# Retiming the expert feed-forward stage in a software-pipelined attention and mixture-of-experts block

A Trainium2 kernel in raw Bass, reviewed for correctness before it was run.

## The reference

~~~python
import numpy as np
import jax
import jax.numpy as jnp
def _softmax(x, axis=-1):
    return jax.nn.softmax(x, axis=axis)
def _gelu(x):
    return jax.nn.gelu(x, approximate=True)
def _silu(x):
    return jax.nn.silu(x)
def _sigmoid(x):
    return jax.nn.sigmoid(x)
def _layernorm(x, axis=-1, eps=1e-05):
    m = jnp.mean(x, axis=axis, keepdims=True)
    v = jnp.var(x, axis=axis, keepdims=True)
    return (x - m) / jnp.sqrt(v + eps)
def _scatter_add(tgt, idx, src, axis=0):
    return tgt.at[idx].add(src)
def _segment_sum(src, seg, n):
    return jax.ops.segment_sum(src, seg, n)
kernel_name = 'mk_seq_postln_d1_jaxref_r8_7b682f'
def setup_inputs(seed: int=0):
    np.random.seed(seed)
    _w = jnp.asarray
    def _L0_attn_setup():
        import jax, jax.numpy as jnp
        import numpy as np
        D_MODEL = 128
        NUM_HEADS = 16
        D_K = D_MODEL // NUM_HEADS
        ROPE_THETA = 10000.0
        def _apply_rope(t):
            S, dk = (t.shape[-2], t.shape[-1])
            inv_freq = 1.0 / ROPE_THETA ** (jnp.arange(0, dk, 2) / dk)
            angles = jnp.outer(jnp.arange(S), inv_freq)
            cos = jnp.repeat(jnp.cos(angles), 2, axis=-1).astype(t.dtype)
            sin = jnp.repeat(jnp.sin(angles), 2, axis=-1).astype(t.dtype)
            t_even = t[..., 0::2]
            t_odd = t[..., 1::2]
            t_rot = jnp.stack([-t_odd, t_even], axis=-1).reshape(t.shape)
            return t * cos + t_rot * sin
        key = jax.random.key(seed)
        kx, kq, kk, kv, ko = jax.random.split(key, 5)
        B, S = (4, 256)
        std = (2.0 / (D_MODEL + D_MODEL)) ** 0.5
        def w(k):
            return jax.random.truncated_normal(k, -3.0, 3.0, (D_MODEL, D_MODEL), jnp.float32) * std
        return {'x': jax.random.normal(kx, (B, S, D_MODEL), jnp.float32), 'Wq': w(kq), 'Wk': w(kk), 'Wv': w(kv), 'Wo': w(ko)}
    _L0_attn_in = _L0_attn_setup()
    def _L0_ffn_setup():
        import jax, jax.numpy as jnp
        import numpy as np
        D, H, E, K, S = (128, 256, 8, 2, 1)
        B, L = (4, 256)
        key = jax.random.key(seed)
        ks = jax.random.split(key, 9)
        std = 0.02
        return {'x': jax.random.normal(ks[0], (B, L, D), dtype=jnp.float32), 'router_w': jax.random.normal(ks[1], (E, D), dtype=jnp.float32) * std, 'experts_bias': jnp.zeros((E,), dtype=jnp.float32), 'w1': jax.random.normal(ks[2], (E, D, H), dtype=jnp.float32) * std, 'w3': jax.random.normal(ks[3], (E, D, H), dtype=jnp.float32) * std, 'w2': jax.random.normal(ks[4], (E, H, D), dtype=jnp.float32) * std, 'sw1': jax.random.normal(ks[5], (S, D, H), dtype=jnp.float32) * std, 'sw3': jax.random.normal(ks[6], (S, D, H), dtype=jnp.float32) * std, 'sw2': jax.random.normal(ks[7], (S, H, D), dtype=jnp.float32) * std}
    _L0_ffn_in = _L0_ffn_setup()
    _d = {'L0_attn_x': _L0_attn_in['x'], 'L0_attn_Wq': _L0_attn_in['Wq'], 'L0_attn_Wk': _L0_attn_in['Wk'], 'L0_attn_Wv': _L0_attn_in['Wv'], 'L0_attn_Wo': _L0_attn_in['Wo'], 'L0_ffn_router_w': _L0_ffn_in['router_w'], 'L0_ffn_experts_bias': _L0_ffn_in['experts_bias'], 'L0_ffn_w1': _L0_ffn_in['w1'], 'L0_ffn_w3': _L0_ffn_in['w3'], 'L0_ffn_w2': _L0_ffn_in['w2'], 'L0_ffn_sw1': _L0_ffn_in['sw1'], 'L0_ffn_sw3': _L0_ffn_in['sw3'], 'L0_ffn_sw2': _L0_ffn_in['sw2']}
    _x0 = _d['L0_attn_x']
    _d['L0_attn_x'] = jax.random.normal(jax.random.fold_in(jax.random.key(seed), 1), (8, 512, 128), dtype=_x0.dtype)
    del _x0
    return _d
def reference(L0_attn_x, L0_attn_Wq, L0_attn_Wk, L0_attn_Wv, L0_attn_Wo, L0_ffn_router_w, L0_ffn_experts_bias, L0_ffn_w1, L0_ffn_w3, L0_ffn_w2, L0_ffn_sw1, L0_ffn_sw3, L0_ffn_sw2):
    def _L0_attn_ref(x, Wq, Wk, Wv, Wo):
        import jax, jax.numpy as jnp
        import numpy as np
        D_MODEL = 128
        NUM_HEADS = 16
        D_K = D_MODEL // NUM_HEADS
        ROPE_THETA = 10000.0
        def _apply_rope(t):
            S, dk = (t.shape[-2], t.shape[-1])
            inv_freq = 1.0 / ROPE_THETA ** (jnp.arange(0, dk, 2) / dk)
            angles = jnp.outer(jnp.arange(S), inv_freq)
            cos = jnp.repeat(jnp.cos(angles), 2, axis=-1).astype(t.dtype)
            sin = jnp.repeat(jnp.sin(angles), 2, axis=-1).astype(t.dtype)
            t_even = t[..., 0::2]
            t_odd = t[..., 1::2]
            t_rot = jnp.stack([-t_odd, t_even], axis=-1).reshape(t.shape)
            return t * cos + t_rot * sin
        B, S, D = x.shape
        H, dk = (NUM_HEADS, D_K)
        q = jnp.einsum('bsi,io->bso', x, Wq).reshape(B, S, H, dk).swapaxes(1, 2)
        k = jnp.einsum('bsi,io->bso', x, Wk).reshape(B, S, H, dk).swapaxes(1, 2)
        v = jnp.einsum('bsi,io->bso', x, Wv).reshape(B, S, H, dk).swapaxes(1, 2)
        q = _apply_rope(q)
        k = _apply_rope(k)
        scores = jnp.einsum('bhqd,bhkd->bhqk', q, k) / dk ** 0.5
        causal = jnp.tril(jnp.ones((S, S), dtype=bool))
        scores = jnp.where(causal, scores, -jnp.inf)
        attn = jax.nn.softmax(scores, axis=-1)
        out = jnp.einsum('bhqk,bhkd->bhqd', attn, v)
        out = out.swapaxes(1, 2).reshape(B, S, D)
        return jnp.einsum('bsi,io->bso', out, Wo)
    def _L0_ffn_ref(x, router_w, experts_bias, w1, w3, w2, sw1, sw3, sw2):
        import jax, jax.numpy as jnp
        import numpy as np
        D, H, E, K, S = (128, 256, 8, 2, 1)
        B, L = (4, 256)
        b, l, d = x.shape
        xf = x.reshape(-1, d)
        sg = jnp.einsum('td,sdh->tsh', xf, sw1)
        su = jnp.einsum('td,sdh->tsh', xf, sw3)
        shared_out = jnp.einsum('tsh,shd->td', jax.nn.silu(sg) * su, sw2)
        logits = xf @ router_w.T + experts_bias
        rw, sel = jax.lax.top_k(logits, K)
        rw = jax.nn.softmax(rw.astype(jnp.float32), axis=-1).astype(x.dtype)
        cw = (jax.nn.one_hot(sel, E, dtype=x.dtype) * rw[..., None]).sum(axis=1)
        g = jnp.einsum('td,edh->teh', xf, w1)
        u = jnp.einsum('td,edh->teh', xf, w3)
        eo = jax.nn.silu(g) * u
        moe_out = jnp.einsum('te,teh,ehd->td', cw, eo, w2)
        return (moe_out + shared_out).reshape(b, l, d)
    x = L0_attn_x
    x = _layernorm(x + _L0_attn_ref(x, L0_attn_Wq, L0_attn_Wk, L0_attn_Wv, L0_attn_Wo), axis=-1)
    x = _layernorm(x + _L0_ffn_ref(x, L0_ffn_router_w, L0_ffn_experts_bias, L0_ffn_w1, L0_ffn_w3, L0_ffn_w2, L0_ffn_sw1, L0_ffn_sw3, L0_ffn_sw2), axis=-1)
    return x
_drawn_inputs = setup_inputs
def setup_inputs(seed=0):
    import zlib
    import numpy as np
    out = dict(_drawn_inputs(seed))
    spreads = {'L0_ffn_experts_bias': (0.0, 0.8)}
    factors = {'L0_ffn_router_w': 8.0,
     'L0_ffn_w1': 8.0,
     'L0_ffn_w3': 8.0,
     'L0_ffn_w2': 8.0,
     'L0_ffn_sw1': 6.965,
     'L0_ffn_sw3': 6.879,
     'L0_ffn_sw2': 6.885}
    for name, (base, spread) in spreads.items():
        noise = np.random.default_rng([zlib.crc32(name.encode()), seed]).standard_normal(out[name].shape)
        drawn = base * np.exp(spread * noise) if base else spread * noise
        out[name] = jnp.asarray(drawn.astype(out[name].dtype))
    for name, factor in factors.items():
        out[name] = (out[name] * factor).astype(out[name].dtype)
    return out
~~~

## The kernel before

This version deadlocked:

~~~text
DeadlockException: Deadlock detected!
simulate(): machine quiescent with 23 timeline(s) still parked — deadlock:
  core 0 I-1536: parked on SemWait { wait: SyncWait { sync_type: semaphore, id: 139, ant_name: Some("gap_done"), wait_mode: sem_ge_reg, wait_value: None, wait_reg: Some("Activation_Activation_later_passes_fori_1423_i_snap_1426") }, receive_overhead_ns: 8 }
  core 0 I-1538: parked on DeviceAcquire { device: Engine { engine: Activation, component: WAIT_STAGE }, role: OTHER, parts: DeviceParts { mask: 65535, mode: 0 } }
  core 0 I-253: parked on SemWait { wait: SyncWait { sync_type: semaphore, id: 111, ant_name: Some("part2"), wait_mode: sem_ge_reg, wait_value: None, wait_reg: Some("SP_tmp_250") }, receive_overhead_ns: 0 }
  core 0 I-3350: parked on DeviceAcquire { device: Engine { engine: PE, component: WAIT_STAGE }, role: OTHER, parts: DeviceParts { mask: 65535, mode: 0 } }
  core 0 I-3350: parked on SemWait { wait: SyncWait { sync_type: semaphore, id: 147, ant_name: Some("scaled_done"), wait_mode: sem_ge_reg, wait_value: None, wait_reg: Some("PE_tmp_3347") }, receive_overhead_ns: 29 }
  core 0 I-3351: parked on DeviceAcquire { device: Engine { engine: PE, component: WAIT_STAGE }, role: OTHER, parts: DeviceParts { mask: 65535, mode: 0 } }
  core 0 I-3352: parked on DeviceAcquire { device: Engine { engine: PE, component: WAIT_STAGE }, role: OTHER, parts: DeviceParts { mask: 65535, mode: 0 } }
[cut]
~~~

~~~python
from contextlib import ExitStack
import concourse.bass as bass
from concourse import mybir
ALU = mybir.AluOpType
ACT = mybir.ActivationFunctionType
F32 = mybir.dt.float32
BF16 = mybir.dt.bfloat16
U32 = mybir.dt.uint32
AX_X = mybir.AxisListType.X
P = 128
NEG = -3.0e38
EPS = 1e-5
SLOTS = [(0, 0), (0, 1), (1, 0), (1, 1), (0, 2), (2, 0)]
def build_block(nc, x, wq, wk, wv, wo, cos, sin, ident, mask, iota, router, bias,
                w1, w3, w2, sw1, sw3, sw2, out):
    B, S, D = x.shape
    E, _, HID = w1.shape
    H = 16
    DK = D // H
    T = S // P
    SCALE = float(DK) ** -0.5
    HALVES = HID // P
    NE = E + 1
    CH = NE * HALVES
    KS = DK * len(SLOTS)
    KZ = 96
    KM = KZ + 3
    PER_PV = 4
    HH = H // 2
    MAX_UNITS = []
    for half in range(2):
        for i in range(T):
            stride = {0: 128, 1: 256, 2: 512, 3: 512}[i]
            n = S // stride
            MAX_UNITS += [(i, half * HH + h, n, stride) for h in range(0, HH, n)]
    NA = len(MAX_UNITS)
    NAH = NA // 2
    PAIRS = H // 2
    PAIR_UNITS = [[(0, 1, 0), (0, 3, 3 * P)], [(0, 0, 0)], [(1, 1, 0), (1, 3, 3 * P)], [(1, 0, 0)],
                  [(0, 2, 0), (1, 2, 2 * P)]]
    NU = len(PAIR_UNITS)
    NB = NU * PAIRS
    GROUPS = H // PER_PV
    UPG = NB // GROUPS
    PRING = 2 * UPG
    def first(s):
        return isinstance(s, int) and s == 0
    def last_one(s):
        return isinstance(s, int) and s == B - 1
    MU = T + 4 + NA
    assert MU % 2 == 0 and NAH % 2 == 0 and T % 2 == 0
    def project_use(s, n):
        return n if first(s) else PASS0 + MU * (s - 1) + T + n
    def max_use(s, u):
        if u < NAH:
            return 4 + u if first(s) else PASS0 + MU * (s - 1) + T + 4 + NAH + u
        return PASS0 + MU * s + T + (0 if last_one(s) else 4) + u - NAH
    def heads_use(s, t):
        return (PASS0 + MU * s + T + NAH if last_one(s) else PASS0 + MU * (s + 1)) + t
    PASS0 = 4 + NAH - T
    def steps(b):
        here = lambda lag: not isinstance(b, int) or 0 <= b - lag < B
        events = []
        def add(at, kind, n, lag):
            events.append((at, len(events), kind, n, lag))
        for v in range(NB):
            add(v, "scores", v, 0)
        for g in range(GROUPS - 1):
            add(VALUES_AT + UPG * (g + 1), "values", g, 0)
        for at, kind, n in PREVIOUS:
            add(at, kind, n, 1)
        add(V_AT, "v", 0, 0)
        for at, kind, n in NEXT:
            add(at, kind, n, -1)
        for half, (begin, end, rows) in enumerate(MAX_AT):
            for k in range(NAH):
                add(begin + (end - begin) * k / (NAH - 1), "max", NAH * half + k, half - 1 if half == 0 else 0)
            add(rows, "max_rows", half, half - 1 if half == 0 else 0)
        for c in range(CH):
            at = UP_AT[0] + (UP_AT[1] - UP_AT[0]) * c / (CH - 1)
            e = c // HALVES
            for behind, kind, n in ((0, "up", c), (LAGS[0], "tanh", c), (LAGS[1], "glu", c)) + \
                    (((LAGS[2], "down", e), (LAGS[3], "scale", e)) if c % HALVES == HALVES - 1 else ()):
                add((at + behind) % NB, kind, n, 1 + int((at + behind) // NB))
        for behind, kind in ((LAGS[3] + 0.5, "ln2_stats"), (LAGS[3] + 1.0, "ln2")):
            add((UP_AT[1] + behind) % NB, kind, 0, 2)
        return [(kind, n, lag) for _, _, kind, n, lag in sorted(events) if here(lag)]
    VALUES_AT, V_AT = 3.5, 4.6
    PREVIOUS = [(3.5, "values", GROUPS - 1), (4.5, "heads_T", 0), (4.55, "norm", 0), (5.5, "heads_T", 1),
                (5.55, "norm", 1), (6.8, "out_T", 0), (7.3, "out", 0), (7.6, "ln1_stats", 0), (8.3, "ln1", 0),
                (9.0, "x1_T", 0), (9.4, "router", 0)]
    NEXT = [(5.0, "x_T", 0), (5.9, "project", 0), (6.6, "project", 1), (7.6, "rope", 0), (8.6, "rest", 0), (9.6, "low", 0)]
    MAX_AT = [(24.0, 36.5, 37.4), (7.2, 17.0, 17.6)]
    UP_AT = (9.8, 48.0)
    LAGS = (0.3, 0.6, 1.0, 1.5)
    with ExitStack() as ctx:
        def sb(name, shape, dt=F32):
            return ctx.enter_context(nc.sbuf_tensor(name, shape, dt))
        def sem(name):
            return ctx.enter_context(nc.semaphore(name))
        wq_sb = sb("wq_sb", [P, D]); wk_sb = sb("wk_sb", [P, D]); wv_sb = sb("wv_sb", [P, D])
        wo_sb = sb("wo_sb", [P, D])
        wqr_sb = sb("wqr_sb", [P, D]); wkr_sb = sb("wkr_sb", [P, D])
        cos_sb = sb("cos_sb", [P, S]); sin_sb = sb("sin_sb", [P, S])
        ident_sb = sb("ident_sb", [P, P]); mask_f = sb("mask_f", [P, P])
        ident_bf = sb("ident_bf", [P, P], BF16); mask_bf = sb("mask_bf", [P, P], BF16)
        iota_sb = sb("iota_sb", [P, E]); bias_sb = sb("bias_sb", [P, E]); router_sb = sb("router_sb", [P, E])
        w1_sb = sb("w1_sb", [P, NE, HID]); w3_sb = sb("w3_sb", [P, NE, HID])
        w2_sb = sb("w2_sb", [P, NE, HALVES, D])
        minus_half = sb("minus_half", [P, T])
        x_t = sb("x_t", [P, T, D]); x_r = sb("x_r", [P, T, D]); xT = sb("xT", [P, S])
        rope_c = sb("rope_c", [P, 2, S]); rope_s = sb("rope_s", [P, 2, S])
        qk = sb("qk", [P, 2, S]); rest = sb("rest", [P, 2, S])
        parts = sb("parts", [P, 3, 2, S], BF16)
        stack = sb("stack", [KM, 2, H, S], BF16)
        va = sb("va", [P, T, H, 32])
        negmax = sb("negmax", [P, H, T]); mrest = sb("mrest", [HH * T, P])
        mparts = sb("mparts", [HH * T, 3, P], BF16)
        probs = sb("probs", [P, PRING, S])
        ot = sb("ot", [P, GROUPS, S]); rden = sb("rden", [P, T, H]); on = sb("on", [P, T, D])
        onT = sb("onT", [P, S])
        r1 = sb("r1", [P, T, D]); stats = sb("stats", [P, T, 6]); mv = sb("mv", [P, T, 2])
        veps = sb("veps", [P, T]); rstd = sb("rstd", [P, T])
        x1 = sb("x1", [P, T, D]); x1T = sb("x1T", [P, S])
        logits = sb("logits", [P, T, E]); top = sb("top", [P, T, 8]); topi = sb("topi", [P, T, 8], U32)
        topf = sb("topf", [P, T, 2]); gap = sb("gap", [P, T]); egap = sb("egap", [P, T])
        den2 = sb("den2", [P, T]); rw = sb("rw", [P, T, 2])
        eq0 = sb("eq0", [P, T, E]); eq1 = sb("eq1", [P, T, E]); cw = sb("cw", [P, T, NE])
        th = sb("th", [P, 2, S]); gate = sb("gate", [P, 2, S]); hid = sb("hid", [P, 4, S])
        scaled = sb("scaled", [P, 2, T, D]); acc = sb("acc", [P, T, D])
        stats2 = sb("stats2", [P, T, 6]); mv2 = sb("mv2", [P, T, 2])
        veps2 = sb("veps2", [P, T]); rstd2 = sb("rstd2", [P, T])
        y_sb = sb("y_sb", [P, T, D])
        scratch = nc.dram_tensor("parts_scratch", [3, 2, P, S], BF16).ap()
        ps = ctx.enter_context(nc.psum_tensor("ps", [P, 8, S], F32))
        SC, M, PV, G, U, Y = 0, 2, 4, 5, 6, 7
        ident_in = sem("ident_in"); first_in = sem("first_in"); w_in = sem("w_in"); x_in = sem("x_in"); setup_v = sem("setup_v"); setup_p = sem("setup_p")
        xT_ps = sem("xT_ps"); xT_sb = sem("xT_sb"); v_ps = sem("v_ps")
        part0 = sem("part0"); part1 = sem("part1"); part2 = sem("part2")
        rest_done = sem("rest_done"); va_sb = sem("va_sb")
        scr_out = sem("scr_out"); stacked = [sem("stacked_first_half"), sem("stacked_second_half")]
        m_filled = sem("m_filled"); m_used = sem("m_used"); maxT_ps = sem("maxT_ps"); max_split = sem("max_split")
        max_in = sem("max_in")
        st_ps = sem("st_ps"); exp_done = sem("exp_done"); masked = sem("masked"); pv_ps = sem("pv_ps")
        ot_sb = sem("ot_sb"); onT_ps = sem("onT_ps")
        onT_sb = sem("onT_sb"); wo_ps = sem("wo_ps"); r1_done = sem("r1_done"); xr_in = sem("xr_in"); qk_sb = sem("qk_sb")
        var1 = sem("var1"); rstd1_done = sem("rstd1_done"); x1_sb = sem("x1_sb"); x1T_ps = sem("x1T_ps")
        x1T_sb = sem("x1T_sb"); logit_ps = sem("logit_ps"); gap_done = sem("gap_done"); egap_done = sem("egap_done")
        g_ps = sem("g_ps"); u_ps = sem("u_ps"); th_done = sem("th_done"); gate_done = sem("gate_done"); hid_done = sem("hid_done")
        y_ps = sem("y_ps"); scaled_done = sem("scaled_done"); acc_done = sem("acc_done")
        var2 = sem("var2"); rstd2_done = sem("rstd2_done"); y_sb_done = sem("y_sb_done"); out_done = sem("out_done")
        max_chain = sem("max_chain"); rden_done = sem("rden_done"); ln1_chain = sem("ln1_chain")
        route_chain = sem("route_chain"); ln2_chain = sem("ln2_chain"); logits_sb = sem("logits_sb")
        passed = sem("passed")
        block = ctx.enter_context(nc.Block())
        STACK = 16 * 2 * len(SLOTS)
        FIRST_LOADS, W_LOADS = 8, 9
        def carry(eng):
            eng.sem_inc(passed, 1)
        def later_passes(eng, run):
            run(1)
            with eng.Fori(2, B - 1) as b:
                run(b)
            run(B - 1)
            run(B)
            run(B + 1)
        @block.sync
        def _(sp):
            def load_x(b):
                if not first(b):
                    sp.wait_ge(xT_ps, b)
                    carry(sp)
                sp.dma_start(x_t[:, :, :], x[b].rearrange("(t p) d -> p t d", p=P)).then_inc(x_in, 16)
            def load_residual(b):
                if not first(b):
                    sp.wait_ge(r1_done, b)
                    carry(sp)
                sp.dma_start(x_r[:, :, :], x[b].rearrange("(t p) d -> p t d", p=P)).then_inc(xr_in, 16)
            def store_parts(s):
                sp.wait_ge(part2, s + 1)
                carry(sp)
                sp.wait_ge(part1, s + 1)
                carry(sp)
                if not first(s):
                    sp.wait_ge(stacked[0], s * STACK)
                    carry(sp)
                    sp.wait_ge(stacked[1], s * STACK)
                    carry(sp)
                sp.dma_start(scratch.rearrange("a c p n -> p a c n"), parts[:, :, :, :]).then_inc(scr_out, 16)
            def stack_parts(s, half):
                sp.wait_ge(scr_out, s * 16 + 16)
                carry(sp)
                if not first(s):
                    sp.wait_ge(st_ps, (s - 1) * NB + (half + 1) * NB // 2)
                    carry(sp)
                for k, both in enumerate(SLOTS):
                    for c, part in enumerate(both):
                        sp.dma_start(stack[DK * k:DK * k + DK, c, half * HH:(half + 1) * HH, :],
                                     scratch[part, c].rearrange("(d h) n -> d h n", h=H)[:, half * HH:(half + 1) * HH, :])\
                          .then_inc(stacked[half], 16)
            def stack_maxima(s, half):
                sp.wait_ge(max_split, 2 * s + half + 1)
                carry(sp)
                for a in range(3):
                    sp.dma_start(stack[KZ + a:KZ + a + 1, 0, half * HH:(half + 1) * HH, :]
                                 .rearrange("o h (t q) -> o (h t) q", q=P), mparts[:, a, :]).then_inc(max_in, 16)
            sp.dma_start(ident_sb[:, :], ident).then_inc(ident_in, 16)
            load_x(0)
            for dst, src in ((wq_sb, wq), (wk_sb, wk), (cos_sb, cos), (sin_sb, sin), (mask_f, mask),
                             (wv_sb, wv), (wo_sb, wo), (router_sb, router)):
                sp.dma_start(dst[:, :], src).then_inc(first_in, 16)
            sp.wait_ge(setup_v, 1)
            store_parts(0)
            stack_parts(0, 0)
            stack_parts(0, 1)
            sp.dma_start(iota_sb[:, :], iota).then_inc(w_in, 16)
            sp.dma_start(bias_sb[:, :], bias.rearrange("(o e) -> o e", o=1).broadcast_to([P, E])).then_inc(w_in, 16)
            for dst, src, shared in ((w1_sb, w1, sw1), (w3_sb, w3, sw3)):
                sp.dma_start(dst[:, 0:E, :], src.rearrange("e d h -> d e h")).then_inc(w_in, 16)
                sp.dma_start(dst[:, E, :], shared[0]).then_inc(w_in, 16)
            for c in range(HALVES):
                sp.dma_start(w2_sb[:, 0:E, c, :], w2[:, c * P:(c + 1) * P, :].rearrange("e p d -> p e d")).then_inc(w_in, 16)
            sp.dma_start(w2_sb[:, E, :, :], sw2[0].rearrange("(c p) d -> p c d", p=P)).then_inc(w_in, 16)
            stack_maxima(0, 0)
            def run(b):
                following, current, previous, oldest = [not isinstance(b, int) or 0 <= b - lag < B for lag in (-1, 0, 1, 2)]
                if following:
                    load_x(b + 1)
                if previous:
                    load_residual(b - 1)
                if current and not first(b):
                    stack_parts(b, 1)
                if following:
                    store_parts(b + 1)
                if oldest:
                    sp.wait_ge(y_sb_done, (b - 2) * T + T)
                    carry(sp)
                    sp.dma_start(out[b - 2].rearrange("(t p) d -> p t d", p=P), y_sb[:, :, :]).then_inc(out_done, 16)
                if current:
                    stack_maxima(b, 1)
                if following:
                    stack_parts(b + 1, 0)
                    stack_maxima(b + 1, 0)
            run(0)
            later_passes(sp, run)
            sp.wait_ge(out_done, 16 * (B + 1))
            carry(sp)
        @block.gpsimd
        def _(pool):
            pool.memset(minus_half[:, :], -0.5).then_inc(setup_p, 1)
            pool.memset(va[:, :, :, :], 0.0).then_inc(setup_p, 1)
            pool.wait_ge(setup_p, 2)
            pool.memset(va[:, :, :, DK:DK + 1], 1.0).then_inc(setup_p, 1)
            pool.wait_ge(setup_p, 3)
            pool.memset(stack[64:KZ, :, :, :], 0.0).then_inc(setup_p, 1)
            pool.wait_ge(setup_p, 4)
            pool.memset(stack[KZ:KM, 1, :, :], 1.0).then_inc(setup_p, 1)
            pool.wait_ge(setup_p, 5)
            pool.memset(rstd[:, 0:1], 0.0).then_inc(scaled_done, 1)
            pool.memset(rstd[:, 1:2], 0.0).then_inc(out_done, 16)
            pool.memset(rstd[:, 2:3], 0.0).then_inc(acc_done, 1)
            pool.memset(rstd[:, 3:4], 0.0).then_inc(hid_done, 1)
            pool.memset(rstd2[:, 0:1], 0.0).then_inc(gate_done, 1)
            def mask_unit(b, v):
                pool.wait_ge(exp_done, b * NB + v + 1)
                carry(pool)
                blocks = PAIR_UNITS[v % NU]
                if len(blocks) == 2:
                    step = blocks[1][2]
                    area = probs[:, v % PRING, 0:step + P]
                    area = bass.AP(area.tensor, area.offset, [list(area.ap[0]), [step, 2], [1, P]])
                    pattern = [[0, 2], [1, P]]
                else:
                    area, pattern = probs[:, v % PRING, 0:P], [[1, P]]
                pool.affine_select(out=area, in_=area, compare_op=ALU.is_ge, fill=0.0, base=0,
                                   pattern=pattern, channel_multiplier=-1).then_inc(masked, 1)
            def add_expert(f, e):
                pool.wait_ge(scaled_done, f * NE + e + 2)
                pool.wait_ge(acc_done, f * NE + e + 1)
                pool.tensor_tensor(acc[:, :, :], x1[:, :, :] if e == 0 else acc[:, :, :],
                                   scaled[:, e % 2, :, :], ALU.add).then_inc(acc_done, 1)
            def rope_sum(s):
                pool.wait_ge(m_used, project_use(s, 3) + 1)
                pool.tensor_tensor(qk[:, :, :], rope_c[:, :, :], rope_s[:, :, :], ALU.add).then_inc(qk_sb, 1)
            def split_rest(s):
                pool.wait_ge(part0, s + 1)
                pool.tensor_tensor(rest[:, :, :], qk[:, :, :], parts[:, 0, :, :], ALU.subtract).then_inc(rest_done, 1)
            def split_low(s):
                pool.wait_ge(part1, s + 1)
                pool.tensor_tensor(parts[:, 2, :, :], rest[:, :, :], parts[:, 1, :, :], ALU.subtract).then_inc(part2, 1)
            def run(b):
                for kind, n, lag in steps(b):
                    s = b - lag
                    if kind == "scores":
                        mask_unit(s, n)
                    elif kind == "rope":
                        rope_sum(s)
                    elif kind == "rest":
                        split_rest(s)
                    elif kind == "low":
                        split_low(s)
                    elif kind == "scale":
                        add_expert(s, n)
                    elif kind == "ln1":
                        pool.wait_ge(var1, s + 1)
                        pool.tensor_tensor(rstd[:, :], veps[:, :], minus_half[:, :], ALU.pow).then_inc(rstd1_done, 1)
                    elif kind == "ln2":
                        pool.wait_ge(var2, s + 1)
                        pool.tensor_tensor(rstd2[:, :], veps2[:, :], minus_half[:, :], ALU.pow).then_inc(rstd2_done, 1)
            rope_sum(0)
            split_rest(0)
            split_low(0)
            run(0)
            later_passes(pool, run)
        @block.scalar
        def _(act):
            def exp_unit(b, v):
                act.wait_ge(st_ps, b * NB + v + 1)
                if v >= PRING:
                    act.wait_ge(pv_ps, b * GROUPS + (v - PRING) // UPG + 1)
                elif not first(b):
                    act.wait_ge(pv_ps, (b - 1) * GROUPS + (v + NB - PRING) // UPG + 1)
                act.activation(probs[:, v % PRING, :], ps[:, SC + v % 2, :], ACT.Exp, scale=SCALE).then_inc(exp_done, 1)
            def copy_xT(b):
                act.wait_ge(xT_ps, b + 1)
                if not first(b):
                    act.wait_ge(v_ps, b)
                act.activation(xT[:, :], ps[:, PV, :], ACT.Copy).then_inc(xT_sb, 1)
            def split_high(b):
                if not first(b):
                    act.wait_ge(scr_out, b * 16)
                act.wait_ge(qk_sb, b + 1)
                act.activation(parts[:, 0, :, :], qk[:, :, :], ACT.Copy).then_inc(part0, 1)
            def split_mid(b):
                act.wait_ge(rest_done, b + 1)
                act.activation(parts[:, 1, :, :], rest[:, :, :], ACT.Copy).then_inc(part1, 1)
            def store_v(b):
                if not first(b):
                    act.wait_ge(pv_ps, b * GROUPS)
                act.wait_ge(v_ps, b + 1)
                act.activation(va[:, :, :, 0:DK], ps[:, PV, :].rearrange("p (t h d) -> p t h d", t=T, h=H),
                               ACT.Copy).then_inc(va_sb, 1)
            def half_tanh(f, c):
                act.wait_ge(g_ps, f * CH + c + 1)
                if not (first(f) and c < 2):
                    act.wait_ge(gate_done, f * CH + c)
                act.activation(th[:, c % 2, :], ps[:, G, :], ACT.Tanh, scale=0.5).then_inc(th_done, 1)
            def run(b):
                for kind, n, lag in steps(b):
                    s = b - lag
                    if kind == "scores":
                        exp_unit(s, n)
                    elif kind == "x_T":
                        copy_xT(s)
                    elif kind == "rope":
                        split_high(s)
                    elif kind == "rest":
                        split_mid(s)
                    elif kind == "v":
                        store_v(s)
                    elif kind == "out":
                        act.wait_ge(onT_ps, s + 1)
                        act.activation(onT[:, :], ps[:, PV, :], ACT.Copy).then_inc(onT_sb, 1)
                    elif kind == "x1_T":
                        act.wait_ge(x1T_ps, s + 1)
                        act.activation(x1T[:, :], ps[:, PV, :], ACT.Copy).then_inc(x1T_sb, 1)
                    elif kind == "router":
                        act.wait_ge(gap_done, s + 1)
                        act.activation(egap[:, :], gap[:, :], ACT.Exp).then_inc(egap_done, 1)
                    elif kind == "tanh":
                        half_tanh(s, n)
            act.wait_ge(setup_p, 5)
            copy_xT(0)
            split_high(0)
            split_mid(0)
            run(0)
            later_passes(act, run)
        @block.tensor
        def _(pe):
            def x_transposes(s):
                pe.wait_ge(x_in, s * 16 + 16)
                if not first(s):
                    pe.wait_ge(va_sb, s)
                for t in range(T):
                    last = pe.transpose(ps[:, PV, t * P:(t + 1) * P], x_t[:, t, :], ident_sb[:, :])
                last.then_inc(xT_ps, 1)
            def project(s, c):
                if c == 0:
                    pe.wait_ge(xT_sb, s + 1)
                for n, w in enumerate(((wq_sb, wqr_sb), (wk_sb, wkr_sb))[c]):
                    use = project_use(s, 2 * c + n)
                    if not (first(s) and c == 0):
                        pe.wait_ge(m_used, use - 1)
                    pe.matmul(ps[:, M + n, :], w[:, :], xT[:, :], start=True, stop=True).then_inc(m_filled, 1)
            def project_v(s):
                if first(s):
                    pe.wait_ge(max_split, 1)
                else:
                    pe.wait_ge(ot_sb, s * GROUPS)
                for t in range(T):
                    last = pe.matmul(ps[:, PV, t * P:(t + 1) * P], xT[:, t * P:(t + 1) * P], wv_sb[:, :],
                                     start=True, stop=True)
                last.then_inc(v_ps, 1)
            def max_unit(s, u):
                i, h0, n, stride = MAX_UNITS[u]
                if u % NAH == 0:
                    pe.wait_ge(stacked[u // NAH], s * STACK + STACK)
                pe.wait_ge(m_used, max_use(s, u) - 1)
                unit = ps[:, M + u % 2, :]
                for k in range(n):
                    at = k * stride
                    w = (i + 1) * P
                    pe.matmul(unit[:, at:at + w], stack[0:KZ, 0, h0 + k, i * P:(i + 1) * P],
                              stack[0:KZ, 1, h0 + k, 0:w], start=True, stop=False)
                    last = pe.matmul(unit[:, at + w - P:at + w], ident_bf[:, :], mask_bf[:, :],
                                     start=False, stop=True)
                last.then_inc(m_filled, 1)
            def max_rows(s, half):
                pe.wait_ge(m_used, max_use(s, half * NAH + NAH - 1) + 1)
                if half == 1:
                    pe.wait_ge(ot_sb, s * GROUPS + 1)
                elif not first(s):
                    pe.wait_ge(ot_sb, s * GROUPS - 1)
                carry(pe)
                pe.transpose(ps[0:HH * T, PV, 0:P], negmax[:, half * HH:(half + 1) * HH, :].rearrange("p h t -> p (h t)"),
                             ident_sb[:, :]).then_inc(maxT_ps, 1)
            def scores_unit(s, v):
                if v % (NB // 2) == 0:
                    pe.wait_ge(max_in, (2 * s + v // (NB // 2) + 1) * 48)
                if not (first(s) and v < 2):
                    pe.wait_ge(exp_done, s * NB + v - 1)
                unit = ps[:, SC + v % 2, :]
                for k, j, at in PAIR_UNITS[v % NU]:
                    h = 2 * (v // NU) + k
                    last = pe.matmul(unit[:, at:at + S - j * P], stack[0:KM, 1, h, j * P:(j + 1) * P],
                                     stack[0:KM, 0, h, j * P:S], start=True, stop=True)
                last.then_inc(st_ps, 1)
            def weighted_values(s, g):
                pe.wait_ge(masked, s * NB + UPG * (g + 1))
                if g == 0:
                    pe.wait_ge(va_sb, s + 1)
                    if not first(s):
                        pe.wait_ge(x1T_sb, s)
                    else:
                        pe.wait_ge(xT_sb, 2)
                elif g == 1:
                    pe.wait_ge(max_split, 2 * s + 2)
                elif g == 3 and not last_one(s):
                    pe.wait_ge(max_split, 2 * s + 3)
                else:
                    pe.wait_ge(ot_sb, s * GROUPS + g)
                for j in range(T):
                    for k in range(PER_PV):
                        n, at = next((n, at) for n, unit in enumerate(PAIR_UNITS)
                                     for kk, jj, at in unit if (kk, jj) == (k % 2, j))
                        v = UPG * g + NU * (k // 2) + n
                        last = pe.matmul(ps[32 * k:32 * k + 32, PV, j * P:S], va[:, j, PER_PV * g + k, :],
                                         probs[:, v % PRING, at:at + S - j * P], start=(j == 0), stop=(j == T - 1),
                                         skip_group_check=True)
                last.then_inc(pv_ps, 1)
            def heads_transposes(s, pair):
                pe.wait_ge(ot_sb, s * GROUPS + GROUPS)
                for t in (2 * pair, 2 * pair + 1):
                    pe.wait_ge(m_used, heads_use(s, t) - 1)
                    for g in range(GROUPS):
                        last = pe.transpose(ps[:, M + t % 2, g * P:(g + 1) * P], ot[:, g, t * P:(t + 1) * P], ident_sb[:, :])
                    last.then_inc(m_filled, 1)
            def out_transposes(s):
                if last_one(s):
                    pe.wait_ge(ot_sb, s * GROUPS + GROUPS)
                elif isinstance(s, int) and s == B - 2:
                    pe.wait_ge(va_sb, s + 2)
                else:
                    pe.wait_ge(xT_sb, s + 3)
                for t in range(T):
                    pe.wait_ge(m_used, heads_use(s, t) + 1)
                    last = pe.transpose(ps[:, PV, t * P:(t + 1) * P], on[:, t, :], ident_sb[:, :])
                last.then_inc(onT_ps, 1)
            def project_out(s):
                pe.wait_ge(onT_sb, s + 1)
                for t in range(T):
                    last = pe.matmul(ps[:, PV, t * P:(t + 1) * P], onT[:, t * P:(t + 1) * P], wo_sb[:, :],
                                     start=True, stop=True)
                last.then_inc(wo_ps, 1)
            def x1_transposes(f):
                for t in range(T):
                    pe.wait_ge(x1_sb, f * T + t + 1)
                    last = pe.transpose(ps[:, PV, t * P:(t + 1) * P], x1[:, t, :], ident_sb[:, :])
                last.then_inc(x1T_ps, 1)
            def route(f):
                pe.wait_ge(x1T_sb, f + 1)
                pe.wait_ge(scaled_done, f * NE + 1)
                for t in range(T):
                    last = pe.matmul(ps[:, Y, t * E:(t + 1) * E], x1T[:, t * P:(t + 1) * P], router_sb[:, :],
                                     start=True, stop=True)
                last.then_inc(logit_ps, 1)
            def up(f, c):
                e, half = c // HALVES, c % HALVES
                if c == 0:
                    pe.wait_ge(x1T_sb, f + 1)
                for bank, w, free, ready in ((G, w1_sb, gate_done, g_ps), (U, w3_sb, hid_done, u_ps)):
                    pe.wait_ge(free, f * CH + c + 1)
                    pe.matmul(ps[:, bank, :], w[:, e, half * P:(half + 1) * P], x1T[:, :], start=True, stop=True)\
                      .then_inc(ready, 1)
            def down(f, e):
                pe.wait_ge(hid_done, f * CH + HALVES * (e + 1) + 1)
                if e == 0:
                    pe.wait_ge(logits_sb, f + 1)
                else:
                    pe.wait_ge(scaled_done, f * NE + e + 1)
                for t in range(T):
                    for half in range(HALVES):
                        c = e * HALVES + half
                        last = pe.matmul(ps[:, Y, t * P:(t + 1) * P], hid[:, c % 4, t * P:(t + 1) * P],
                                         w2_sb[:, e, half, :], start=(half == 0), stop=(half == HALVES - 1))
                last.then_inc(y_ps, 1)
            def run(b):
                for kind, n, lag in steps(b):
                    s = b - lag
                    if kind == "max":
                        max_unit(s, n)
                    elif kind == "max_rows":
                        max_rows(s, n)
                    elif kind == "scores":
                        scores_unit(s, n)
                    elif kind == "values":
                        weighted_values(s, n)
                    elif kind == "x_T":
                        x_transposes(s)
                    elif kind == "project":
                        project(s, n)
                    elif kind == "v":
                        project_v(s)
                    elif kind == "heads_T":
                        heads_transposes(s, n)
                    elif kind == "out_T":
                        out_transposes(s)
                    elif kind == "out":
                        project_out(s)
                    elif kind == "x1_T":
                        x1_transposes(s)
                    elif kind == "router":
                        route(s)
                    elif kind == "up":
                        up(s, n)
                    elif kind == "down":
                        down(s, n)
            pe.wait_ge(ident_in, 16)
            x_transposes(0)
            pe.wait_ge(setup_v, 5)
            project(0, 0)
            project(0, 1)
            pe.wait_ge(setup_v, 7)
            pe.wait_ge(setup_p, 5)
            for u in range(NAH):
                max_unit(0, u)
            max_rows(0, 0)
            run(0)
            pe.wait_ge(w_in, 16 * W_LOADS)
            later_passes(pe, run)
        @block.vector
        def _(dve):
            dve.memset(stack[32:64, :, :, :], 0.0).then_inc(setup_v, 1)
            dve.wait_ge(first_in, 16 * FIRST_LOADS)
            for src, dst in ((wq_sb, wqr_sb), (wk_sb, wkr_sb)):
                s4 = src[:, :].rearrange("p (a e h) -> p a e h", e=2, h=H)
                d4 = dst[:, :].rearrange("p (a e h) -> p a e h", e=2, h=H)
                dve.tensor_scalar(d4[:, :, 0, :], s4[:, :, 1, :], -1.0, None, ALU.mult).then_inc(setup_v, 1)
                dve.tensor_copy(d4[:, :, 1, :], s4[:, :, 0, :]).then_inc(setup_v, 1)
            dve.tensor_copy(ident_bf[:, :], ident_sb[:, :]).then_inc(setup_v, 1)
            dve.tensor_copy(mask_bf[:, :], mask_f[:, :]).then_inc(setup_v, 1)
            def link(ins, semaphore, value):
                ins.then_inc(semaphore, 1)
                dve.wait_ge(semaphore, value)
            def rope_products(s, c):
                if not first(s):
                    dve.wait_ge(qk_sb, s)
                for n, (dst, table) in enumerate(((rope_c, cos_sb), (rope_s, sin_sb))):
                    dve.wait_ge(m_filled, project_use(s, 2 * c + n) + 1)
                    dve.tensor_tensor(dst[:, c, :], ps[:, M + n, :], table[:, :], ALU.mult).then_inc(m_used, 1)
            def max_unit(s, u):
                i, h0, n, stride = MAX_UNITS[u]
                dve.wait_ge(m_filled, max_use(s, u) + 1)
                unit = ps[:, M + u % 2, :].rearrange("p (h s) -> p h s", s=stride)
                dve.tensor_reduce(negmax[:, h0:h0 + n, i], unit[:, :, 0:(i + 1) * P], AX_X, ALU.max,
                                  negate=True).then_inc(m_used, 1)
            def split_max(s, half):
                k = 2 * s + half
                dve.wait_ge(maxT_ps, k + 1)
                mT = ps[0:HH * T, PV, 0:P]
                link(dve.tensor_copy(mparts[:, 0, :], mT), max_chain, 3 * k + 1)
                link(dve.tensor_tensor(mrest[:, :], mT, mparts[:, 0, :], ALU.subtract), max_chain, 3 * k + 2)
                link(dve.tensor_copy(mparts[:, 1, :], mrest[:, :]), max_chain, 3 * k + 3)
                dve.tensor_tensor(mparts[:, 2, :], mrest[:, :], mparts[:, 1, :], ALU.subtract).then_inc(max_split, 1)
            def values_out(s, g):
                dve.wait_ge(pv_ps, s * GROUPS + g + 1)
                dve.tensor_copy(ot[:, g, :], ps[:, PV, :]).then_inc(ot_sb, 1)
            def normalize(s, pair):
                tiles = (2 * pair, 2 * pair + 1)
                for t in tiles:
                    dve.wait_ge(m_filled, heads_use(s, t) + 1)
                    oq = ps[:, M + t % 2, :].rearrange("p (h c) -> p h c", c=32)
                    ins = dve.reciprocal(rden[:, t, :], oq[:, :, DK])
                link(ins, rden_done, 2 * s + pair + 1)
                for t in tiles:
                    oq = ps[:, M + t % 2, :].rearrange("p (h c) -> p h c", c=32)
                    dve.tensor_tensor(on[:, t, :].rearrange("p (h d) -> p h d", d=DK), oq[:, :, 0:DK],
                                      rden[:, t, :].rearrange("p (h o) -> p h o", o=1).broadcast_to([P, H, DK]),
                                      ALU.mult).then_inc(m_used, 1)
            def layernorm_stats(b, src, st, m, ve, chain, var_sem):
                for t in range(T):
                    ins = dve.bn_stats(st[:, t, :], src[:, t, :])
                link(ins, chain, 2 * b + 1)
                carry(dve)
                for t in range(T):
                    ins = dve.bn_aggr(m[:, t, :], st[:, t, :])
                link(ins, chain, 2 * b + 2)
                dve.tensor_scalar(ve[:, :], m[:, :, 1], EPS, None, ALU.add).then_inc(var_sem, 1)
            def layernorm_end(b, src, m, rs, rstd_sem, dst, dst_sem):
                dve.wait_ge(rstd_sem, b + 1)
                for t in range(T):
                    dve.tensor_scalar(dst[:, t, :], src[:, t, :], m[:, t, 0:1], rs[:, t:t + 1],
                                      ALU.subtract, ALU.mult).then_inc(dst_sem, 1)
            def layernorm1_stats(b):
                dve.wait_ge(wo_ps, b + 1)
                dve.wait_ge(xr_in, b * 16 + 16)
                link(dve.tensor_tensor(r1[:, :, :], x_r[:, :, :], ps[:, PV, :].rearrange("p (t d) -> p t d", t=T), ALU.add),
                     r1_done, b + 1)
                layernorm_stats(b, r1, stats, mv, veps, ln1_chain, var1)
            def layernorm1_end(b):
                if not first(b):
                    dve.wait_ge(acc_done, (b - 1) * NE + 2)
                layernorm_end(b, r1, mv, rstd, rstd1_done, x1, x1_sb)
            def route(f):
                step = [ROUTE * f]
                def step_on(ins):
                    step[0] = step[0] + 1
                    link(ins, route_chain, step[0])
                dve.wait_ge(logit_ps, f + 1)
                link(dve.tensor_tensor(logits[:, :, :], ps[:, Y, 0:T * E].rearrange("p (t e) -> p t e", t=T),
                                       bias_sb[:, :].rearrange("p (o e) -> p o e", o=1).broadcast_to([P, T, E]), ALU.add),
                     logits_sb, f + 1)
                carry(dve)
                for t in range(T):
                    ins = dve.max(top[:, t, :], logits[:, t, :])
                step_on(ins)
                carry(dve)
                for t in range(T):
                    ins = dve.max_index(topi[:, t, :], top[:, t, :], logits[:, t, :])
                dve.tensor_tensor(gap[:, :], top[:, :, 1], top[:, :, 0], ALU.subtract).then_inc(gap_done, 1)
                step_on(ins)
                step_on(dve.tensor_copy(topf[:, :, :], topi[:, :, 0:2]))
                dve.wait_ge(egap_done, f + 1)
                step_on(dve.tensor_scalar(den2[:, :], egap[:, :], 2.0, 2.0, ALU.mult, ALU.add))
                step_on(dve.reciprocal(rw[:, :, 0], den2[:, :]))
                step_on(dve.tensor_tensor(rw[:, :, 1], rw[:, :, 0], egap[:, :], ALU.mult))
                for n, eq in enumerate((eq0, eq1)):
                    ins = dve.tensor_tensor(eq[:, :, :], iota_sb[:, :].rearrange("p (o e) -> p o e", o=1).broadcast_to([P, T, E]),
                                            topf[:, :, n:n + 1].broadcast_to([P, T, E]), ALU.is_equal)
                step_on(ins)
                for n, eq in enumerate((eq0, eq1)):
                    ins = dve.tensor_tensor(eq[:, :, :], eq[:, :, :], rw[:, :, n:n + 1].broadcast_to([P, T, E]), ALU.mult)
                step_on(ins)
                dve.tensor_tensor(cw[:, :, 0:E], eq0[:, :, :], eq1[:, :, :], ALU.add)
                step_on(dve.memset(cw[:, :, E:NE], 0.5))
            ROUTE = 9
            def gated(f, c):
                dve.wait_ge(th_done, f * CH + c + 1)
                link(dve.scalar_tensor_tensor(out=gate[:, c % 2, :], in0=th[:, c % 2, :], scalar=1.0, in1=ps[:, G, :],
                                              op0=ALU.add, op1=ALU.mult), gate_done, f * CH + c + 2)
                dve.wait_ge(u_ps, f * CH + c + 1)
                if c >= 4:
                    dve.wait_ge(y_ps, f * NE + (c - 4) // HALVES + 1)
                dve.tensor_tensor(hid[:, c % 4, :], gate[:, c % 2, :], ps[:, U, :], ALU.mult).then_inc(hid_done, 1)
            def scale_expert(f, e):
                dve.wait_ge(y_ps, f * NE + e + 1)
                if e >= 2:
                    dve.wait_ge(acc_done, f * NE + e)
                dve.tensor_tensor(scaled[:, e % 2, :, :], ps[:, Y, :].rearrange("p (t d) -> p t d", t=T),
                                  cw[:, :, e:e + 1].broadcast_to([P, T, D]), ALU.mult).then_inc(scaled_done, 1)
            def layernorm2_stats(f):
                dve.wait_ge(acc_done, f * NE + NE + 1)
                layernorm_stats(f, acc, stats2, mv2, veps2, ln2_chain, var2)
            def layernorm2_end(f):
                dve.wait_ge(out_done, f * 16 + 16)
                layernorm_end(f, acc, mv2, rstd2, rstd2_done, y_sb, y_sb_done)
            def run(b):
                for kind, n, lag in steps(b):
                    s = b - lag
                    if kind == "max":
                        max_unit(s, n)
                    elif kind == "max_rows":
                        split_max(s, n)
                    elif kind == "values":
                        values_out(s, n)
                    elif kind == "project":
                        rope_products(s, n)
                    elif kind == "norm":
                        normalize(s, n)
                    elif kind == "ln1_stats":
                        layernorm1_stats(s)
                    elif kind == "ln1":
                        layernorm1_end(s)
                    elif kind == "router":
                        route(s)
                    elif kind == "glu":
                        gated(s, n)
                    elif kind == "scale":
                        scale_expert(s, n)
                    elif kind == "ln2_stats":
                        layernorm2_stats(s)
                    elif kind == "ln2":
                        layernorm2_end(s)
            rope_products(0, 0)
            rope_products(0, 1)
            for u in range(NAH):
                max_unit(0, u)
            split_max(0, 0)
            run(0)
            dve.wait_ge(w_in, 16 * W_LOADS)
            later_passes(dve, run)
_INS = ["x", "wq", "wk", "wv", "wo", "cos", "sin", "ident", "mask", "iota", "router", "bias",
        "w1", "w3", "w2", "sw1", "sw3", "sw2"]
def kernel(L0_attn_x, L0_attn_Wq, L0_attn_Wk, L0_attn_Wv, L0_attn_Wo, L0_ffn_router_w, L0_ffn_experts_bias,
           L0_ffn_w1, L0_ffn_w3, L0_ffn_w2, L0_ffn_sw1, L0_ffn_sw3, L0_ffn_sw2):
    import numpy as np
    import concourse.bacc as bacc
    from concourse.bass_utils import run_bass_kernel_spmd
    B, S, D = L0_attn_x.shape
    H, E = 16, L0_ffn_w1.shape[0]
    dk = D // H
    inv_freq = (1.0 / 10000.0 ** (np.arange(0, dk, 2, dtype=np.float32) / np.float32(dk))).astype(np.float32)
    angles = np.outer(np.arange(S, dtype=np.float32), inv_freq).astype(np.float32)
    table = lambda f: np.repeat(np.repeat(f(angles).astype(np.float32), 2, axis=1).T, H, axis=0)
    by_dim = lambda w: np.asarray(w).reshape(D, H, dk).transpose(0, 2, 1).reshape(D, D)
    arrays = {
        "x": L0_attn_x, "wq": by_dim(L0_attn_Wq), "wk": by_dim(L0_attn_Wk), "wv": L0_attn_Wv, "wo": L0_attn_Wo,
        "cos": table(np.cos), "sin": table(np.sin), "ident": np.eye(P, dtype=np.float32),
        "mask": np.triu(np.full((P, P), NEG, np.float32), 1),
        "iota": np.tile(np.arange(E, dtype=np.float32), (P, 1)),
        "router": np.asarray(L0_ffn_router_w).T, "bias": L0_ffn_experts_bias,
        "w1": L0_ffn_w1, "w3": L0_ffn_w3, "w2": L0_ffn_w2, "sw1": L0_ffn_sw1, "sw3": L0_ffn_sw3, "sw2": L0_ffn_sw2,
    }
    arrays = {f"in_{k}": np.ascontiguousarray(v) for k, v in arrays.items()}
    nc = bacc.Bacc("TRN2", target_bir_lowering=False, num_devices=1)
    args = [nc.dram_tensor(f"in_{k}", arrays[f"in_{k}"].shape, mybir.dt.from_np(arrays[f"in_{k}"].dtype),
                           kind="ExternalInput").ap() for k in _INS]
    out = nc.dram_tensor("out", (B, S, D), F32, kind="ExternalOutput").ap()
    build_block(nc, *args, out)
    r = run_bass_kernel_spmd(nc, [arrays], core_ids=[0])
    return r.results[0]["out"]
~~~

## The change

The kernel runs eight sequences through attention, layer norm, a top-2 router with eight experts and a shared expert, and a second layer norm. Most passes overlap three or more sequences. All compute engines walk the same sorted event list from `steps(b)`, and hand-written semaphores guard each buffer. The change ends the spread of the 18 up-projection chunks at 47.0 instead of 48.0, so each sequence's last expert and second layer norm come one slot earlier in the pass that finishes it.

~~~diff
--- before.py
+++ after.py
@@ -90,9 +90,9 @@
                 (5.55, "norm", 1), (6.8, "out_T", 0), (7.3, "out", 0), (7.6, "ln1_stats", 0), (8.3, "ln1", 0),
                 (9.0, "x1_T", 0), (9.4, "router", 0)]
     NEXT = [(5.0, "x_T", 0), (5.9, "project", 0), (6.6, "project", 1), (7.6, "rope", 0), (8.6, "rest", 0), (9.6, "low", 0)]
     MAX_AT = [(24.0, 36.5, 37.4), (7.2, 17.0, 17.6)]
-    UP_AT = (9.8, 48.0)
+    UP_AT = (9.8, 47.0)
     LAGS = (0.3, 0.6, 1.0, 1.5)
     with ExitStack() as ctx:
         def sb(name, shape, dt=F32):
             return ctx.enter_context(nc.sbuf_tensor(name, shape, dt))
~~~

## The check

The check is the build for the chip, then a run in the instruction-level simulator with its race detector on. The run must end, and the outputs must be finite and agree with the reference within bounds. The ways it can end:

A. it passes
B. a data race: two accesses to the same memory (SBUF, PSUM or DRAM) that nothing orders, a PSUM bank conflict among them
C. a semaphore race: a wait that different increments can meet, or an increment or clear that is not ordered with a wait and can change what the wait sees
D. deadlock or hang: instructions wait on each other for ever, whether the build finds the cycle, the simulator stops, or the run times out
E. NaN or inf turns up in an output or on the way
F. wrong values: finite, but they differ from the reference by more than the check allows
G. a read of memory that was never written or still holds another tile's data, or an access out of bounds
H. the build refuses the kernel: no space, an operand or instruction that the hardware rules do not allow, or a check of the builder such as low-precision accumulation
I. the chip stops the program with an error

## The review, before the run

Every compute engine walks one sorted list. A cycle therefore needs a wait whose producing event sorts later, a loop of waits within one event, or an SP wait out of step with that list.

**The old cycle.** Here NB=40, NE=9 and CH=18.
- With the end at 48.0, the last `scale` fell at 49.5, which is 9.5 with lag 2. `router` is at 9.4 with lag 1.
- PE's `route` has `pe.wait_ge(scaled_done, f * NE + 1)`, meaning all nine experts of f-1. DVE reaches that last scale only after its own `route`, which waits for `logit_ps`.
- It first bites at f=1 in pass 2. That matches PE parked on `scaled_done` and ACT on `gap_done`.

**New positions.** The spacing is 37.2/17 = 2.188.
- c=13 is at 38.25, and its scale at 39.75 stays in lag 1. c=14 wraps to 0.44 with lag 2.
- c=17: up 7.0, tanh 7.3, glu 7.6, down 8.0, scale 8.5. Then `ln2_stats` 9.0 and `ln2` 9.5.
- Scale at 8.5 now precedes `router` at 9.4 on DVE.
- Near-ties (up with scores 7, tanh with `out`, glu with `ln1_stats`, `ln2_stats` with `x1_T`) have no dependency that either order would reverse.

**FFN buffers**
- x1T: the last `up` (7.0) precedes `x1_T` (9.0) on PE, and ACT overwrites only after `x1T_ps`.
- x1: `dve.wait_ge(acc_done, (b - 1) * NE + 2)` covers its reader, expert 0's add.
- cw: expert 8's read at 8.5 precedes the rewrite at 9.4, and DVE's `route` waits for `logit_ps`, which PE raises only after its `scaled_done` wait covers that read.
- Bank Y: `route` waits for all old scales, `down(f,0)` for `logits_sb`, and later downs for the preceding scale.
- Banks G and U: `up` waits for `f * CH + c + 1` on `gate_done` and `hid_done`. With the initial 1, that means chunk c-1 is consumed. DVE reads G only after `th_done`, so ACT and DVE do not collide there.
- hid: c>=4 waits for `y_ps`. For c<4, DVE has already waited for the previous sequence's last `y_ps` in its scale at 8.5.
- scaled: e>=2 waits for `acc_done`. For e=0 and 1, `layernorm2_stats` has waited for `f * NE + NE + 1`.
- acc: DVE's `ln2` reads end at 9.5. The next expert 0 add is at 13.5 and waits for a later DVE scale.
- y_sb: `out_done` starts at 16 from Pool. The wait `f * 16 + 16` needs the store of f-1, issued one pass earlier.

**SP.** After the two loads and the half-1 stack, the order is parts store (9.6), output store (9.5), half-1 maxima (17.6), half-0 stack (19), half-0 maxima (37.4). Consumers are at 20, 24 and the next pass, so the output wait blocks nothing needed earlier.

**M banks.** There are 52 uses per steady pass: heads 4, project 4, max 22+22. `PASS0` = 22 places pass 0's first use at 26, after 4 projections and 22 maxima. Parity matches the bank, and the last sequence's pass drops the 4 projections of a following sequence.

**PV bank.** The order is values 3, v, x_T, out_T, out, x1_T, values 0, max rows, values 1, values 2, max rows. Each step waits for the preceding evacuation, directly or through the chain. The four heads of a group write separate 32-partition quadrants, which the Trainium skill's "PSUM — Partial Sum Buffer" treats as independent accumulation regions.

**Rings.** `probs` reuse waits for the group two back. `mparts` reuse is covered because PE waited for `max_in` before the next `maxT_ps`.

**Edges.** Passes 8 and 9 emit only valid lags. In the `Fori`, `first` is false for lag-2 s=0, but only chunks c>=14 fall there, and they want the wait anyway. `last_one` is false for s=7 at b=6, and no event there consults it.

**Values and build.** No operand, shape or arithmetic changes. The previous version built and simulated into pass 2.

**Least trust.** The 9.0–9.5 window deserves the least trust. `x1_T`, `ln2_stats`, `router` and `ln2` interleave there, with a DVE–ACT round trip inside `route`. DVE's order there is scale, ln2_stats, route, ln2, and each wait is fed by an earlier event or within its own event. The remaining doubt is code past pass 2, which the earlier run never reached.

A 0.87, B 0.04, C 0.02, D 0.04, E 0.005, F 0.015, G 0.005, H 0.003, I 0.002

Forecast: A

## The result

The version passed the check.

## Why

The four compute engines PE, ACT, DVE and Pool walk the sorted list from `steps(b)`; SP follows its own fixed order. A wait whose increment comes from an event later in that list can close a cycle. The change moves part of the expert stage within that list and touches no operand.

**The decisive place, the router.** In the earlier try, the last chunk sat at 48.0, so the last expert's `scale` sat at 49.5. That is position 9.5 with lag 2, and `router` is at 9.4 with lag 1.

In code order DVE therefore held `route(f)` first and `scale_expert(f-1, 8)` after it. PE had `down(f-1, 8)` at 9.0 and then its own `route(f)`.
- PE's `route` waits at `pe.wait_ge(scaled_done, f * NE + 1)`.
- DVE's `route` waits at `dve.wait_ge(logit_ps, f + 1)`, which PE raises only after that wait.
- The scale PE needs lies behind DVE's wait.

For f=1, in pass 2, PE wants 10. There had been one increment from Pool's memset and eight scales of sequence 0, which makes 9. The tool text fits: PE is parked on `scaled_done`, ACT on `gap_done` and SP on `part2`, whose Pool event at 9.6 lies behind the missing scale. The DVE line is not in the printed part, so its position is read from the code.

With the end at 47.0, `scale` falls at 8.5, ahead of `router` in the list, so DVE scales before it routes, and PE has issued that expert's `down` at 8.0 before its own `route`. The tenth increment comes first. That the run now ends supports this reading, since nothing else changed.

**The second layer norm.** DVE waits at `dve.wait_ge(acc_done, f * NE + NE + 1)` at 9.0, after Pool's last add at 8.5. Pool's power step at 9.5 waits for `var2`, which DVE raises at 9.0. DVE then runs `route` before the end step at 9.5, and nothing in `route` needs that end step.

**Buffers shared by two sequences.**
- Bank Y: the `scaled_done` wait in `route` covers the last read of the old expert output. `pe.wait_ge(logits_sb, f + 1)` covers the logits before `down` overwrites them.
- x1T: the last `up` is at 7.0. PE issues `x1_T` at 9.0, and ACT overwrites x1T only after `x1T_ps`.
- x1: `dve.wait_ge(acc_done, (b - 1) * NE + 2)` holds the new write until expert 0's add has read the old value.
- hid: chunks 0 to 3 have no `y_ps` wait of their own. DVE's last `scale` has already waited for the previous sequence's final `y_ps`.

**Small slips that would bring the cycle back (not run).** In exact arithmetic, the condition for avoiding this cycle is end + 1.5 - 40 < 9.4, so the end must stay below 47.9. At exactly 9.4, `router` sorts first because it is added earlier. Raising the last of `LAGS` to 2.5 has the same effect. Moving `router` below 9.0 would deadlock in another way, since PE's `route` would wait for `x1T_sb` ahead of PE's own `x1_T`.

**Not settled.** One pass shows that this order is live and the values agree. It does not show whether the kernel became faster than some other cure, nor how it behaves at other batch sizes.

## On a chip

No chip run is shown. The values step keeps four heads in one PSUM bank under `skip_group_check=True`, one per 32-partition quadrant. The Trainium skill's "PSUM — Partial Sum Buffer" measures groups in different quadrants as independent on trn2 but says a mistake there gives wrong numbers without an error, so only a comparison on the chip closes that point.

## The review in hindsight

The deciding step was to compute wrapped positions for both ends: 49.5 becomes 9.5, after `router` at 9.4, while 48.5 becomes 8.5, before it. The review then matched the old cycle to the printed parked waits and counted `scaled_done` as "all nine experts of f-1". That explained the earlier deadlock and showed that the new order removes it.

It went on to check what the shift brought close together, namely `x1_T`, `ln2_stats`, `router` and `ln2`, and found each wait fed from earlier or from within its own event. The buffers reused across sequences were each closed by a wait, `cw` by the chain through `scaled_done` and `logit_ps`.

One small gap: the list of near-ties leaves out `down` of the last expert at 8.0, which ties with `scores` 8 on PE. It does no harm. `down` waits for `hid_done` and `scaled_done`, `scores` for `exp_done`, and neither order makes one feed the other. The PV paragraph states the order of eleven uses but quotes none of the waits behind it. The waits are in the code, and the change does not touch them.

## What to carry to other kernels

When engines follow one shared event list with hand-written waits, compute every event's wrapped position and lag after a timing constant changes, then check that each increment's event sorts before the event that waits for it, or that both lie in one event whose waits form no loop. Pay most attention where one bank or buffer passes from one sequence to the next, as with `scaled_done` and `router` here: a tenth of a slot separated the deadlocking order from the limit. Count the semaphore with its initial increments included, because a first sequence can pass a wait that the second cannot meet.
